# Message stage: the one-hot comparison row moves into PSUM beside the edge-weight products, and the pipelines of the vector and tensor engines are reordered to suit

A Trainium2 kernel in raw Bass, reviewed for correctness before it was run.

## The reference

~~~python
import numpy as np
import jax
import jax.numpy as jnp
def _softmax(x, axis=-1):
    return jax.nn.softmax(x, axis=axis)
def _gelu(x):
    return jax.nn.gelu(x, approximate=True)
def _silu(x):
    return jax.nn.silu(x)
def _sigmoid(x):
    return jax.nn.sigmoid(x)
def _layernorm(x, axis=-1, eps=1e-05):
    m = jnp.mean(x, axis=axis, keepdims=True)
    v = jnp.var(x, axis=axis, keepdims=True)
    return (x - m) / jnp.sqrt(v + eps)
def _scatter_add(tgt, idx, src, axis=0):
    return tgt.at[idx].add(src)
def _segment_sum(src, seg, n):
    return jax.ops.segment_sum(src, seg, n)
kernel_name = 'mk_gnn_resnorm_d2_gnn_r8_ef4315'
def setup_inputs(seed: int=0):
    np.random.seed(seed)
    _w = jnp.asarray
    def _rec_inputs():
        import jax
        import jax.numpy as jnp
        _gk = jax.random.key(seed)
        x = -0.0003713 + 1 * jax.random.normal(jax.random.fold_in(_gk, 1), (12500, 128), jnp.float32)
        _s = jax.random.randint(jax.random.fold_in(_gk, 2), (200000,), 0, 12500, jnp.int32)
        _d = jax.random.randint(jax.random.fold_in(_gk, 3), (200000,), 0, 12500, jnp.int32)
        _loop = jnp.arange(12500, dtype=jnp.int32)
        src = jnp.concatenate([_s, _d, _loop])
        dst = jnp.concatenate([_d, _s, _loop])
        _o = jnp.argsort(dst, stable=True)
        src = src[_o]
        dst = dst[_o]
        edge_attr_64 = 0.000189758 + 1.00013 * jax.random.normal(jax.random.fold_in(_gk, 12), (412500, 64), jnp.float32)
        return (x, src, dst, edge_attr_64)
    x, src, dst, edge_attr_64 = _rec_inputs()
    def _L0_gnn_setup():
        import jax, jax.numpy as jnp
        import numpy as np
        NUM_STEPS = 1
        def _seg_mean(vals, idx, num_nodes):
            s = jax.ops.segment_sum(vals, idx, num_segments=num_nodes)
            cnt = jax.ops.segment_sum(jnp.ones((vals.shape[0],), vals.dtype), idx, num_segments=num_nodes)
            return s / jnp.maximum(cnt, 1.0)[:, None]
        def _gru_cell(a, h, w_ih, w_hh, b_ih, b_hh):
            gi = a @ w_ih.T + b_ih
            gh = h @ w_hh.T + b_hh
            H = h.shape[1]
            i_r, i_z, i_n = (gi[:, :H], gi[:, H:2 * H], gi[:, 2 * H:])
            h_r, h_z, h_n = (gh[:, :H], gh[:, H:2 * H], gh[:, 2 * H:])
            r = jax.nn.sigmoid(i_r + h_r)
            z = jax.nn.sigmoid(i_z + h_z)
            n = jnp.tanh(i_n + r * h_n)
            return (1.0 - z) * n + z * h
        key = jax.random.key(seed)
        ks = jax.random.split(key, 8)
        N, E, H = (12500, 80000, 128)
        sc = 1.0 / np.sqrt(H)
        feat = jax.random.normal(ks[0], (N, H), jnp.float32)
        src = jax.random.randint(ks[1], (E,), 0, N, jnp.int32)
        dst = jax.random.randint(ks[2], (E,), 0, N, jnp.int32)
        W_in = jax.random.normal(ks[3], (H, H), jnp.float32) * sc
        W_out = jax.random.normal(ks[4], (H, H), jnp.float32) * sc
        w_ih = jax.random.normal(ks[5], (3 * H, 2 * H), jnp.float32) * sc
        w_hh = jax.random.normal(ks[6], (3 * H, H), jnp.float32) * sc
        return {'feat': feat, 'src': src, 'dst': dst, 'W_in': W_in, 'b_in': jnp.zeros((H,), jnp.float32), 'W_out': W_out, 'b_out': jnp.zeros((H,), jnp.float32), 'w_ih': w_ih, 'w_hh': w_hh, 'b_ih': jnp.zeros((3 * H,), jnp.float32), 'b_hh': jnp.zeros((3 * H,), jnp.float32)}
    _L0_gnn_all = _L0_gnn_setup()
    _L0_gnn_in = {k: v for k, v in _L0_gnn_all.items() if k in ('W_in', 'b_in', 'W_out', 'b_out', 'w_ih', 'w_hh', 'b_ih', 'b_hh')}
    del _L0_gnn_all
    def _L1_gnn_setup():
        import jax, jax.numpy as jnp
        import numpy as np
        N = 6250
        E = 100000
        D = 128
        BOND = 64
        key = jax.random.key(seed)
        ks = jax.random.split(key, 8)
        h = jax.random.normal(ks[0], (N, D), dtype=jnp.float32)
        edge_index = jax.random.randint(ks[1], (2, E), 0, N, dtype=jnp.int64)
        bond_emb = jax.random.normal(ks[2], (E, BOND), dtype=jnp.float32)
        lim1 = 1.0 / np.sqrt(2 * D + BOND)
        W1 = jax.random.uniform(ks[3], (2 * D + BOND, D), minval=-lim1, maxval=lim1, dtype=jnp.float32)
        b1 = jnp.zeros((D,), dtype=jnp.float32)
        lim2 = 1.0 / np.sqrt(D)
        W2 = jax.random.uniform(ks[4], (D, D), minval=-lim2, maxval=lim2, dtype=jnp.float32)
        b2 = jnp.zeros((D,), dtype=jnp.float32)
        lim3 = 1.0 / np.sqrt(BOND)
        Wa = jax.random.uniform(ks[5], (BOND, 1), minval=-lim3, maxval=lim3, dtype=jnp.float32)
        ba = jnp.zeros((1,), dtype=jnp.float32)
        return {'h': h, 'edge_index': edge_index, 'bond_emb': bond_emb, 'W1': W1, 'b1': b1, 'W2': W2, 'b2': b2, 'Wa': Wa, 'ba': ba}
    _L1_gnn_all = _L1_gnn_setup()
    _L1_gnn_in = {k: v for k, v in _L1_gnn_all.items() if k in ('W1', 'b1', 'W2', 'b2', 'Wa', 'ba')}
    del _L1_gnn_all
    return {'x': x, 'src': src, 'dst': dst, 'edge_attr_64': edge_attr_64, 'L0_gnn_W_in': _L0_gnn_in['W_in'], 'L0_gnn_b_in': _L0_gnn_in['b_in'], 'L0_gnn_W_out': _L0_gnn_in['W_out'], 'L0_gnn_b_out': _L0_gnn_in['b_out'], 'L0_gnn_w_ih': _L0_gnn_in['w_ih'], 'L0_gnn_w_hh': _L0_gnn_in['w_hh'], 'L0_gnn_b_ih': _L0_gnn_in['b_ih'], 'L0_gnn_b_hh': _L0_gnn_in['b_hh'], 'L1_gnn_W1': _L1_gnn_in['W1'], 'L1_gnn_b1': _L1_gnn_in['b1'], 'L1_gnn_W2': _L1_gnn_in['W2'], 'L1_gnn_b2': _L1_gnn_in['b2'], 'L1_gnn_Wa': _L1_gnn_in['Wa'], 'L1_gnn_ba': _L1_gnn_in['ba']}
def reference(x, src, dst, edge_attr_64, L0_gnn_W_in, L0_gnn_b_in, L0_gnn_W_out, L0_gnn_b_out, L0_gnn_w_ih, L0_gnn_w_hh, L0_gnn_b_ih, L0_gnn_b_hh, L1_gnn_W1, L1_gnn_b1, L1_gnn_W2, L1_gnn_b2, L1_gnn_Wa, L1_gnn_ba):
    import jax
    import jax.numpy as jnp
    def _L0_gnn_ref(feat, src, dst, W_in, b_in, W_out, b_out, w_ih, w_hh, b_ih, b_hh):
        import jax, jax.numpy as jnp
        import numpy as np
        NUM_STEPS = 1
        def _seg_mean(vals, idx, num_nodes):
            s = jax.ops.segment_sum(vals, idx, num_segments=num_nodes)
            cnt = jax.ops.segment_sum(jnp.ones((vals.shape[0],), vals.dtype), idx, num_segments=num_nodes)
            return s / jnp.maximum(cnt, 1.0)[:, None]
        def _gru_cell(a, h, w_ih, w_hh, b_ih, b_hh):
            gi = a @ w_ih.T + b_ih
            gh = h @ w_hh.T + b_hh
            H = h.shape[1]
            i_r, i_z, i_n = (gi[:, :H], gi[:, H:2 * H], gi[:, 2 * H:])
            h_r, h_z, h_n = (gh[:, :H], gh[:, H:2 * H], gh[:, 2 * H:])
            r = jax.nn.sigmoid(i_r + h_r)
            z = jax.nn.sigmoid(i_z + h_z)
            n = jnp.tanh(i_n + r * h_n)
            return (1.0 - z) * n + z * h
        N = feat.shape[0]
        h = feat
        for _ in range(NUM_STEPS):
            feat_in = h @ W_in.T + b_in
            feat_out = h @ W_out.T + b_out
            a_in = _seg_mean(feat_in[src], dst, N)
            a_out = _seg_mean(feat_out[dst], src, N)
            a = jnp.concatenate((a_in, a_out), axis=1)
            h = _gru_cell(a, h, w_ih, w_hh, b_ih, b_hh)
        return h
    def _L1_gnn_ref(h, edge_index, bond_emb, W1, b1, W2, b2, Wa, ba):
        import jax, jax.numpy as jnp
        import numpy as np
        N = 6250
        E = 100000
        D = 128
        BOND = 64
        row, col = (edge_index[0], edge_index[1])
        bond_weights = jax.nn.sigmoid(bond_emb @ Wa + ba)
        messages = jnp.concatenate([h[row], h[col], bond_emb], axis=-1)
        messages = jax.nn.relu(messages @ W1 + b1) @ W2 + b2
        messages = messages * bond_weights
        h_new = jax.ops.segment_sum(messages, row, num_segments=h.shape[0])
        return h + h_new
    edge_index = jnp.stack([src, dst])
    x = _layernorm(x + _L0_gnn_ref(x, src, dst, L0_gnn_W_in, L0_gnn_b_in, L0_gnn_W_out, L0_gnn_b_out, L0_gnn_w_ih, L0_gnn_w_hh, L0_gnn_b_ih, L0_gnn_b_hh), axis=-1)
    x = _layernorm(x + _L1_gnn_ref(x, edge_index, edge_attr_64, L1_gnn_W1, L1_gnn_b1, L1_gnn_W2, L1_gnn_b2, L1_gnn_Wa, L1_gnn_ba), axis=-1)
    return x
_drawn_inputs = setup_inputs
def setup_inputs(seed=0):
    import zlib
    import numpy as np
    out = dict(_drawn_inputs(seed))
    spreads = {'L0_gnn_b_in': (0.0, 0.285),
     'L0_gnn_b_out': (0.0, 0.287),
     'L0_gnn_b_ih': (0.0, 0.316),
     'L0_gnn_b_hh': (0.0, 0.491),
     'L1_gnn_b1': (0.0, 0.1),
     'L1_gnn_b2': (0.0, 0.1)}
    factors = {}
    for name, (base, spread) in spreads.items():
        noise = np.random.default_rng([zlib.crc32(name.encode()), seed]).standard_normal(out[name].shape)
        drawn = base * np.exp(spread * noise) if base else spread * noise
        out[name] = jnp.asarray(drawn.astype(out[name].dtype))
    for name, factor in factors.items():
        out[name] = (out[name] * factor).astype(out[name].dtype)
    return out
~~~

## The kernel before

This version passed the check below.

Parts that the change does not touch are left out, as marked.

~~~python
import concourse.bass as bass
from concourse import mybir
import numpy as np
F32 = mybir.dt.float32
I32 = mybir.dt.int32
BF16 = mybir.dt.bfloat16
ALU = mybir.AluOpType
ACT = mybir.ActivationFunctionType
AXX = mybir.AxisListType.X
P = 128
N, D, E, BOND = 12500, 128, 412500, 64
NB = -(-N // P)
NPAD = NB * P
LAST = N - (NB - 1) * P
HU, HV = 13, 8
BK = HU * HV
TP = 125
TT = E // TP
assert TP * TT == E and BK >= NB
RING = 16
HALF = RING // 2
QUAD = 4
TURNS = -(-(E // P + NB) // RING)
SLOTS = TURNS * RING
assert SLOTS >= (E + NB * (P - 1)) // P
SG = 27
SCOLS = P * SG
assert SCOLS >= SLOTS + RING
HS = SLOTS // 2
SIDE = HS * P
A_TURNS, B_TURNS = 112, 110
S_TURNS = A_TURNS + B_TURNS
assert A_TURNS * RING >= (SIDE + NB * (P - 1)) // P
assert B_TURNS * RING >= (E - SIDE + 2 * NB * (P - 1)) // P
SG_S = A_TURNS * RING // P
S_COLS = 2 * P * SG_S
assert S_COLS >= S_TURNS * RING + RING
QW = 4
QUADROWS = QW * P
QPS = 5
QSTEPS = HS // HALF
QSIDE = QSTEPS // 2 * QPS
assert QSIDE >= (SIDE + NB * (QUADROWS - 1)) // QUADROWS
assert QSIDE >= (E - SIDE + NB * (P - 1) + NB * (QUADROWS - 1)) // QUADROWS
SG_Q = 5
Q_COLS = QSIDE + P * SG_Q
assert P * SG_Q >= QSIDE + QPS
MIX = 16
assert MIX >= HALF + QPS and (QSTEPS + 1) * MIX <= S_COLS
HC, CG = 110, 5
HSTEPS = TT // HC
assert HSTEPS * HC == TT and HSTEPS % 2 == 0 and HC % CG == 0 and CG * HU <= P
PT = 10
PIECES = 3 * D
XW = PIECES // 2
HEAD = 2
IDS = HEAD + BOND
XS = IDS + 2
REC = XS + D + 1
WIN = REC - IDS
SRC_NONE, DST_NONE = NB * P, 16000
COPIES = 5
PACKET = 11
STRIPES = 4
assert E % (COPIES * STRIPES * PACKET) == 0
SPARTS = 4
assert TURNS % SPARTS == 0
XSLOTS = 7
WHOLE = TP // 16 * 16
RINGW = 10528
GROUPS_D, B_GROUP, PLANES = SG * P // HALF, HS // HALF, 7
SRC_HI, SRC_LO, GATHER, LOCAL, BUCKET, SRC, DST = range(PLANES)
TRIO = 3
assert SG % TRIO == 0 and TRIO * P <= 512
GRPS = 4
DEEP = GRPS * HALF
LOOK = 2 * GRPS
# ... lines 78 to 104 left out
class Core:
    def __init__(self, nc, ins, out):
        self.nc, self.ins, self.out = nc, ins, out
        def sb(name, shape, dt=F32):
            return nc.alloc_sbuf_tensor(name, shape, dt)
# ... lines 110 to 141 left out
        self.bank = [nc.alloc_psum_tensor(f"bank{n}", [P, 512], F32) for n in range(8)]
        self.iota_p = self.bank[7][:, 0:P]
        def dram(name, shape, dt=F32):
            return nc.dram_tensor(name, shape, dt).ap()
# ... lines 146 to 160 left out
        self.s_copy = [nc.alloc_semaphore(f"bonds_copied{k}") for k in range(COPIES)]
        self.s_xpad = nc.alloc_semaphore("x_padded_out")
        self.s_w = nc.alloc_semaphore("weights_in")
        self.s_acc0 = nc.alloc_semaphore("sums_zeroed")
    def part(self, first, words):
        return self.ring[:, first:first + words]
    def sem(self, name):
        self.stage_sems.append(self.nc.alloc_semaphore(name))
# ... lines 169 to 177 left out
def load_constants_and_count(c):
# ... lines 179 to 203 left out
    with nc.Block() as block:
# ... lines 205 to 223 left out
        def _(act):
            act.dma_start(c.consts[:, :], ins["consts"]).then_inc(s_const, 16)
            for n, name, width, part in ((W_IN, "W_in", D, P), (W_OUT, "W_out", D, P), (W_IH1, "w_ih1", 3 * D, P),
                                         (W_IH2, "w_ih2", 3 * D, P), (W_HH, "w_hh", 3 * D, P), (W_1A, "W1a", D, P),
                                         (W_1B, "W1b", D, P), (W_2, "W2", D, P), (W_1C, "W1c", D, BOND)):
                act.dma_start(c.weight(n, width, part), ins[name]).then_inc(c.s_w, 16)
            act.dma_start(c.w[0:BOND, W_A * D:W_A * D + 1], ins["Wa"]).then_inc(c.s_w, 16)
            for n, name, width in ((B_IH, "b_ih", 3 * D), (B_HH, "b_hh", 3 * D), (B_1, "b1", D)):
                act.dma_start(c.rows[0:1, n * D:n * D + width], ins[name]).then_inc(c.s_w, 16)
            act.dma_start(c.b2[:, :], ins["b2"].to_broadcast([P, D])).then_inc(c.s_w, 16)
            act.dma_start(c.ba[:, :], ins["ba"].to_broadcast([P, 1])).then_inc(c.s_w, 16)
            act.wait_ge(s_pads, 1)
            for edges in c.edges:
                act.dma_start(edges[SIDE:SIDE + QUADROWS, :].rearrange("(p k) r -> p k r", k=QW),
                             blank.unsqueeze(1).to_broadcast([P, QW, REC])).then_inc(s_out, 16)
            act.dma_start(c.bond_d[E:E + P, :], blank_x[:, 0:BOND]).then_inc(s_out, 16)
            act.dma_start(c.x_pad[N:NPAD, :], blank_x[0:NPAD - N, :]).then_inc(s_out, 16)
# ... lines 241 to 254 left out
        def _(dve):
# ... lines 256 to 264 left out
            nc.vector.tensor_copy(c.ident_b[:, :], c.ident).then_inc(s_z, 1)
            nc.vector.tensor_copy(c.iota_b[:, :], c.iota).then_inc(s_z, 1)
            dve.wait_ge(s_ids[1], 32)
            with dve.Fori(0, HSTEPS // 2) as i:
                step.loop(i, 4)
                for n in range(2):
# ... lines 271 to 274 left out
                    for dig, hot, width in ((digits[0], us[n], HU), (digits[1], vs[n], HV)):
                        nc.vector.tensor_tensor(
                            hot, dig.unsqueeze(2).to_broadcast([TP, HC, width]),
                            c.iota[0:TP, 0:width].unsqueeze(1).to_broadcast([TP, HC, width]),
                            ALU.is_equal).then_inc(s_dig, 1)
                    dve.wait_ge(s_dig, 4 * i + 2 * n + 2)
            step.end(HSTEPS // 2)
# ... lines 282 to 376 left out
S_STARTS, S_BLOCKS, D_STARTS, D_BLOCKS = 0, 32, 64, 96
def sort_by_dst(c):
# ... lines 379 to 394 left out
    TU = TT // PT
    with nc.Block() as block:
# ... lines 397 to 401 left out
        def _(dve):
            unsorted = nc.vector.value_load(c.flag[0:1, 0:1], min_val=0, max_val=E)
            with dve.If(unsorted > 0):
                step = Chain(dve, s_step)
                dve.wait_ge(s_run, 16)
                with dve.Fori(0, TU) as i:
# ... lines 408 to 412 left out
                    for k in range(PT):
                        step.link(nc.vector.tensor_scalar(hi_i, pair[:, k, 1:2], 7, None, ALU.logical_shift_right))
                        step.link(nc.vector.tensor_copy(hi, hi_i))
                        nc.vector.tensor_scalar(hot, c.iota_b[0:TP, 0:NB], hi, None, ALU.is_equal).then_inc(s_h, 1)
                        dve.wait_ge(s_rank, i * PT + k + 1)
                        step.link(nc.vector.tensor_tensor(tmp, ranks, run, ALU.add))
# ... lines 419 to 434 left out
        def _(pool):
            unsorted = nc.gpsimd.value_load(c.flag[0:1, 0:1], min_val=0, max_val=E)
            with pool.If(unsorted > 0):
                with pool.Fori(0, TU) as i:
# ... lines 439 to 443 left out
                    for k in range(PT):
                        pool.wait_ge(s_pos, i * PT + k + 1)
                        pool.sem_inc(s_go, 1)
                        pool.indirect_dma_start(
                            out=c.ids_d, out_offset=bass.IndirectOffsetOnAxis(ap=pos[:, k:k + 1], axis=0),
                            in_=pair[:, k, :], in_offset=None).then_inc(s_sc[k], 16)
                        pool.indirect_dma_start(
                            out=c.bond_d, out_offset=bass.IndirectOffsetOnAxis(ap=pos[:, k:k + 1], axis=0),
# ... lines 452 to 460 left out
def list_ids_by_slot(c):
# ... lines 462 to 464 left out
    STEPS, W = SG // TRIO, TRIO * P
# ... lines 466 to 544 left out
def sum_in_first(c):
# ... lines 546 to 552 left out
    PAIRS, BANKS, W = HALF // 2, 4, D + 1
    TURNS_P = B_GROUP // LOOK
# ... lines 555 to 570 left out
    with nc.Block() as block:
# ... lines 572 to 595 left out
        def _(dve):
            nc.vector.tensor_copy(c.iota_p, c.iota).then_inc(s_ready, 1)
            nc.vector.memset(gath[:, :, D:W], 1.0).then_inc(s_zero, 1)
            nc.vector.memset(c.p3_x[:, NB - 1:NB + 1, :], 0.0).then_inc(s_zero, 1)
            dve.wait_ge(s_zero, 2)
            dve.wait_ge(s_ready, 1)
            def mark(i, g, ahead=0):
# ... lines 603 to 605 left out
                nc.vector.tensor_tensor(hot[g % 2], local.unsqueeze(2).to_broadcast([P, HALF, P]),
                                        c.iota_p.unsqueeze(1).to_broadcast([P, HALF, P]), ALU.is_equal).then_inc(s_hot, 1)
                dve.wait_ge(s_digits_read, u + 1)
                for hot_d, plane, width in ((his[g % 2], SRC_HI, HU), (los[g % 2], SRC_LO, HV)):
                    for s in range(2):
                        digit = ids[g][:, plane + 4 * s, :].bitcast(I32)
                        nc.vector.tensor_tensor(hot_d[:, s, :, :], digit.unsqueeze(2).to_broadcast([P, HALF, width]),
                                                c.iota_p[:, 0:width].unsqueeze(1).to_broadcast([P, HALF, width]),
                                                ALU.is_equal).then_inc(s_digits, 1)
            def turn(i):
                for g in range(LOOK):
# ... lines 617 to 638 left out
        def _(act):
            act.wait_ge(s_zero, 2)
            act.dma_start(c.p3_x[:, 0:NB - 1, :], c.ins["x"][0:(NB - 1) * P, :].rearrange("(b p) d -> p b d", p=P)).then_inc(s_x, 16)
            act.dma_start(c.p3_x[0:LAST, NB - 1, :], c.ins["x"][(NB - 1) * P:N, :]).then_inc(s_x, 16)
            act.dma_start(c.x_pad[0:N, :], c.ins["x"]).then_inc(c.s_xpad, 16)
            aside = nc.scalar.value_load(c.flag[0:1, 1:2], min_val=0, max_val=E + P)
            for k in range(COPIES):
                rows_k = E // COPIES
                into = c.bond_d[bass.ds(aside + k * rows_k, rows_k), :]
                act.dma_start(into.rearrange("(s a r) b -> a s (r b)", s=STRIPES, r=PACKET),
                              c.ins["bond"][k * rows_k:(k + 1) * rows_k, :].rearrange(
                                  "(s a r) b -> a s (r b)", s=STRIPES, r=PACKET)).then_inc(c.s_copy[k], 16)
            act.wait_ge(s_x, 32)
            act.wait_ge(c.s_xpad, 16)
        @block.gpsimd
# ... lines 654 to 668 left out
        def _(pe):
# ... lines 670 to 687 left out
            with pe.Fori(0, TURNS_P) as i:
                for g in range(LOOK):
                    u = i * LOOK + g
                    count(u, g)
                    pe.wait_ge(s_hot, u + 1)
                    for r in range(PAIRS):
                        pe.wait_ge(s_acc, u * HALF + (2 * r + 2))
# ... lines 695 to 708 left out
def sort_records(c):
# ... lines 710 to 736 left out
    with nc.Block() as block:
# ... lines 738 to 777 left out
        def _(dve):
            nc.vector.memset(rec[:, :, REC - 1], 1.0).then_inc(s_first, 1)
            dve.wait_ge(s_first, 1)
            def decode(i, g, ahead=0):
# ... lines 782 to 784 left out
                nc.vector.tensor_tensor(hot[g % 2], ids[g][:, 0, :].unsqueeze(2).to_broadcast([P, HALF, P]),
                                        c.iota_p.unsqueeze(1).to_broadcast([P, HALF, P]), ALU.is_equal).then_inc(s_hot, 1)
                nc.vector.tensor_tensor(hist[g % 2], ids[g][:, 1, :].bitcast(I32).unsqueeze(2).to_broadcast([P, HALF, BK1]),
                                        c.iota_p[:, 0:BK1].unsqueeze(1).to_broadcast([P, HALF, BK1]),
                                        ALU.is_equal).then_inc(s_hot, 1)
            def place(i, q):
                g, ks = q // 2, slice(QUAD * q, QUAD * (q + 1))
# ... lines 792 to 807 left out
        def _(pe):
# ... lines 809 to 819 left out
            def turn_hot(i, q):
                pe.wait_ge(s_hot, i * QUADS + (2 * (q // 2) + 1))
                pe.wait_ge(s_tc, i * QUADS + (q + 1))
                for j in range(QUAD):
                    last = nc.tensor.transpose(turned[q % 2][:, j, :], hot[q // 2 % 2][:, QUAD * q % HALF + j, :], c.ident_b[:, :])
                last.then_inc(s_t, 1)
            def rank(i, q):
                pe.wait_ge(s_hot, i * QUADS + (2 * (q // 2) + 2))
                for j in range(QUAD):
                    last = count(c.before, j, q)
# ... lines 830 to 832 left out
            def catch_up(i, q):
                pe.wait_ge(s_read, i * DEEP + QUAD * (q + 1))
                for j in range(QUAD):
                    count(c.after, j, q)
                    if j:
                        add_total(0, j, j, q)
            def find(i, q):
                blocks = slot_values(c, mybir.EngineType.PE, D_BLOCKS, i * DEEP + QUAD * q, QUAD)
                pe.wait_ge(s_tc, i * QUADS + (q + 3))
                pe.wait_ge(s_xv, i * (2 * QUADS) + 2 * (q + 1))
                for j in range(QUAD):
                    x = c.p3_x[:, bass.ds(blocks[j], 1), :].rearrange("p o d -> p (o d)")
                    last = nc.tensor.matmul(found[q % 2][:, j, :], hot_t[q % 2][:, j, :], x, start=True, stop=True,
                                            skip_group_check=True)
                last.then_inc(s_x, 1)
            pe.sem_inc(s_tc, 2)
            turn_hot(0, 0)
# ... lines 850 to 859 left out
        def _(act):
# ... lines 861 to 864 left out
            with act.Fori(0, TURNS_R) as i:
                for q in range(QUADS):
                    copy_hot(i + (q + 1) // QUADS, (q + 1) % QUADS)
                    ks = slice(QUAD * q, QUAD * (q + 1))
                    for k in range(QUAD * q, QUAD * (q + 1)):
                        act.wait_ge(s_bond[k], 16 * i + 16)
                    act.wait_ge(s_hot, i * QUADS + (2 * (q // 2) + 2))
                    both = rec[:, ks, 0:2 * IDS].rearrange("p k (h w) -> p k h w", h=2)[:, :, :, 0:2]
                    nc.scalar.copy(both, ids[q // 2][:, 2:4, QUAD * q % HALF:QUAD * q % HALF + QUAD]
                                   .rearrange("p j k -> p k j").unsqueeze(2).to_broadcast([P, QUAD, 2, 2])).then_inc(s_xv, 1)
                    act.wait_ge(s_x, i * QUADS + (q + 1))
                    nc.scalar.copy(rec[:, ks, XS:XS + D], found[q % 2]).then_inc(s_xv, 1)
        @block.gpsimd
# ... lines 878 to 891 left out
def sum_rest(c):
# ... lines 893 to 898 left out
    PAIRS, IN_BANKS, W = HALF // 2, 2, D + 1
    GROUPS = ((0, 3), (3, QPS))
# ... lines 901 to 912 left out
    with nc.Block() as block:
# ... lines 914 to 940 left out
        def _(dve):
# ... lines 942 to 945 left out
            def prepare_in(i, g, ahead=0):
                a, b = g % 2 * HALF, (g % 2 + 1) * HALF
                dve.wait_ge(s_ids[g], 16 * i + (16 * ahead + 16))
                nc.vector.tensor_tensor(hot_in[:, a:b, :], ids[g][:, 1, :].unsqueeze(2).to_broadcast([P, HALF, P]),
                                        c.iota_p.unsqueeze(1).to_broadcast([P, HALF, P]), ALU.is_equal).then_inc(s_hot_in, 1)
            def prepare_out(i, g, h, ahead=0):
                a, b = GROUPS[h]
# ... lines 953 to 958 left out
                nc.vector.tensor_tensor(hot_out[:, a * QW:b * QW, :], lo.unsqueeze(2).to_broadcast([P, (b - a) * QW, P]),
                                        c.iota_p.unsqueeze(1).to_broadcast([P, (b - a) * QW, P]),
                                        ALU.is_equal).then_inc(s_hot_out, 1)
            def add_in(u, r, blocks):
                dve.wait_ge(s_agg_in, u * PAIRS + (GRPS * PAIRS + r + 1))
# ... lines 964 to 1048 left out
def node_update(c):
# ... lines 1050 to 1059 left out
    W = D + 1
# ... lines 1061 to 1083 left out
    FOUR = 4
    G = -(-NB // FOUR)
# ... lines 1086 to 1096 left out
    TURN, TURNS_N = 2 * XSLOTS, NB // (2 * XSLOTS)
    with nc.Block() as block:
# ... lines 1099 to 1140 left out
        def _(dve):
# ... lines 1142 to 1151 left out
            for k, sums in enumerate((c.acc, c.sum_out)):
                nc.vector.tensor_scalar(has[:, :, :, k], sums[:, :, D:W].to_broadcast([P, NB + 1, 3]), 1.0, None,
                                        ALU.min).then_inc(s_rc, 1)
            step.wait()
# ... lines 1156 to 1173 left out
            def gru(i, j):
# ... lines 1175 to 1183 left out
                dve.wait_ge(s_y, b + 1)
                dve.sem_inc(s_go, 1)
                step.link(nc.vector.bn_stats(st, y))
                dve.sem_inc(s_go, 1)
                step.link(nc.vector.bn_aggr(st2, st))
                nc.vector.tensor_copy(flat(mv[:, bass.ds(b, 1), :]), st2).then_inc(s_var, 1)
# ... lines 1190 to 1213 left out
        def _(pe):
            pe.wait_ge(c.s_w, 15 * 16)
            pe.wait_ge(s_zero, 4)
            pe.wait_ge(s_col, 32)
            nc.tensor.matmul(c.bank[0][:, 0:3 * D], c.weight(W_IN), c.weight(W_IH1, 3 * D), start=True, stop=True)
            nc.tensor.matmul(c.bank[1][:, 0:3 * D], c.weight(W_OUT), c.weight(W_IH2, 3 * D), start=True, stop=True)
            nc.tensor.matmul(c.bank[2][:, 0:3 * D], col_in, c.weight(W_IH1, 3 * D), start=True, stop=False,
                             skip_group_check=True)
            nc.tensor.matmul(c.bank[2][:, 0:3 * D], col_out, c.weight(W_IH2, 3 * D), start=False, stop=False,
                             skip_group_check=True)
            nc.tensor.matmul(c.bank[2][:, 0:2 * D], third, row(B_HH, 2 * D), start=False, stop=False,
                             skip_group_check=True)
            nc.tensor.matmul(c.bank[2][:, 0:3 * D], third, row(B_IH, 3 * D), start=False, stop=True,
                             skip_group_check=True)
            nc.tensor.matmul(c.bank[3][:, 0:D], third, row(B_HH + 2), start=True, stop=True).then_inc(s_fold, 1)
            def transposes(i, j):
# ... lines 1230 to 1246 left out
            def gate(i, j):
# ... lines 1248 to 1251 left out
                nc.tensor.matmul(gates[n][:, 0:3 * D], in_t, c.weight(W_IH1, 3 * D), start=True, stop=False,
                                 skip_group_check=True)
                nc.tensor.matmul(gates[n][:, 0:3 * D], out_t, c.weight(W_IH2, 3 * D), start=False, stop=False,
                                 skip_group_check=True)
                nc.tensor.matmul(gates[n][:, 0:2 * D], x_t, c.weight(W_HH, 2 * D), start=False, stop=False,
                                 skip_group_check=True)
                nc.tensor.matmul(gates[n][:, 0:3 * D], has_t[n], rows9[:, 0:3 * D], start=False, stop=True,
                                 skip_group_check=True)
                nc.tensor.matmul(cand[n][:, 0:D], x_t, c.weight(W_HH + 2), start=True, stop=False)
                nc.tensor.matmul(cand[n][:, 0:D], has_t[n], rows9[:, 3 * D:4 * D], start=False,
# ... lines 1262 to 1270 left out
            def transpose(g):
# ... lines 1272 to 1276 left out
                last.then_inc(s_ht, 1)
            def products(g):
                pe.wait_ge(s_htc, g + 1)
                if g >= 2:
                    pe.wait_ge(s_high, g - 1)
                    pe.wait_ge(s_q, g - 1)
                to_p, to_q = c.bank[2 + g % 2], c.bank[4 + g % 2]
                nc.tensor.matmul(by_block(to_p, g), c.ones[0:3, :], b1_rows.unsqueeze(1).to_broadcast([3, len(blocks(g)), D]),
                                 start=True, stop=False, skip_group_check=True)
                for k in range(len(blocks(g))):
                    cols = slice(k * D, (k + 1) * D)
                    nc.tensor.matmul(to_p[:, cols], hT[g % 2][:, cols], c.weight(W_1A), start=False,
                                     stop=(k == len(blocks(g)) - 1), skip_group_check=True)
                    last = nc.tensor.matmul(to_q[:, cols], hT[g % 2][:, cols], c.weight(W_1B), start=True, stop=True,
                                            skip_group_check=True)
                last.then_inc(s_pq, 1)
            transpose(0)
            for g in range(G):
                if g + 1 < G:
                    transpose(g + 1)
                products(g)
        @block.scalar
        def _(act):
            def scale(b, n):
                act.wait_ge(s_t, b + 1)
                for to, sums, rc in ((m_in[n], c.acc, rc_in), (m_out[n], c.sum_out, rc_out)):
                    nc.scalar.activation(to, flat(sums[:, bass.ds(b, 1), 0:D]), ACT.Copy,
                                         scale=rc[:, bass.ds(b, 1)]).then_inc(s_mean, 1)
            def copy(b, n):
# ... lines 1306 to 1329 left out
                gate(TURNS_N - 1, j, TURN - 1 - j)
            act.wait_ge(s_var, NB + 2)
            nc.scalar.activation(rstd, rstd, ACT.Sqrt).then_inc(s_std, 1)
            def copy_h(g):
                act.wait_ge(s_ht, g + 1)
                if g >= 2:
                    act.wait_ge(s_pq, g - 1)
                nc.scalar.copy(hT[g % 2][:, 0:size(g)], turned[g % 2][:, 0:size(g)]).then_inc(s_htc, 1)
            def take_products(g):
                act.wait_ge(s_pq, g + 1)
                nc.scalar.copy(those(c.p3_x, g), by_block(c.bank[2 + g % 2], g)).then_inc(s_high, 1)
                if g >= 2:
                    act.wait_ge(s_qout[g % 2], 16 * (g // 2))
                nc.scalar.copy(q[g % 2][:, 0:size(g)], c.bank[4 + g % 2][:, 0:size(g)]).then_inc(s_q, 1)
            copy_h(0)
            for g in range(G):
                if g + 1 < G:
                    copy_h(g + 1)
                take_products(g)
def messages(c):
    nc, ins = c.nc, c.ins
    OCTS, PAIR, BANKS_M = 4, 2 * BOND, ((0, 3), (3, 6), (6, HALF))
    s_zero, s_wide, s_ld, s_g = c.sem("m_zeroed"), c.sem("m_wide_in"), c.sems("m_loaded", OCTS), c.sems("m_gathered", OCTS)
    s_idx, s_lo, s_hot, s_t, s_tc = (c.sem("m_index"), c.sem("m_local"), c.sem("m_onehot"), c.sem("m_transposed"),
                                     c.sem("m_t_copied"))
    s_x, s_pre, s_w, s_msg, s_agg, s_acc = (c.sem("m_pre_done"), c.sem("m_pre_added"), c.sem("m_weights"), c.sem("m_msg"),
                                            c.sem("m_sum_done"), c.sem("m_added"))
    s_go = c.sem("m_go")
    EW, TURNS_M = HEAD + BOND, S_TURNS * RING // (OCTS * HALF)
    ALL = 16 * HALF
    beyond = c.p3_flat[:, (NB + 1) * D:(NB + 1) * XW]
    gath = [beyond[:, g * HALF * D:(g + 1) * HALF * D].rearrange("p (k d) -> p k d", d=D) for g in range(OCTS)]
    top = OCTS * HALF * D
    msg = [beyond[:, top + n * HALF * (D + 1):top + (n + 1) * HALF * (D + 1)].rearrange("p (k d) -> p k d", d=D + 1)
           for n in range(2)]
    assert top + 2 * HALF * (D + 1) <= (NB + 1) * (XW - D)
    edge = [c.part(g * HALF * EW, HALF * EW).rearrange("p (k r) -> p k r", r=2 * EW) for g in range(OCTS)]
    top = OCTS * HALF * EW
    onehot = [c.part(top + g * HALF * P, HALF * P).rearrange("p (k d) -> p k d", d=P) for g in range(OCTS)]
    top += OCTS * HALF * P
    hot_t = [c.part(top + n * HALF * P, HALF * P).rearrange("p (k d) -> p k d", d=P) for n in range(2)]
    top += 2 * HALF * P
    bond_t = [c.part(top + n * HALF // 2 * P, HALF // 2 * P).rearrange("p (k d) -> p k d", d=P) for n in range(2)]
    top += HALF * P
    wide = c.part(top, 2 * D)
    wide_a = c.part(top + 2 * D, 2)
    assert top + 2 * D + 2 <= RINGW
    lo = [c.small[:, 8 * g:8 * g + 8] for g in range(OCTS)]
    gidx = [c.small[:, 64 + 8 * g:72 + 8 * g].bitcast(I32) for g in range(OCTS)]
    t_bank = c.bank[0][:, :].bitcast(BF16).rearrange("p (k d) -> p k d", d=P)
    b_bank = c.bank[1][:, :].rearrange("p (k d) -> p k d", d=P)
    x_bank, w_bank, sums = c.bank[2:4], c.bank[4][:, 0:HALF], c.bank[5:8]
    X_0, T_0, TC_0, PRE_0, W_0, MSG_0, AGG_0, ACC_0 = 4, OCTS, 2, 2, 1, OCTS * HALF, 6, HALF
    with nc.Block() as block:
        @block.sync
        def _(sp):
            sp.wait_ge(s_zero, 4)
            for n in range(2):
                sp.dma_start(wide[n * BOND:(n + 1) * BOND, n * D:(n + 1) * D], ins["W1c"]).then_inc(s_wide, 16)
                with nc.allow_non_contiguous_dma(reason="one value per partition"):
                    sp.dma_start(wide_a[n * BOND:(n + 1) * BOND, n:n + 1], ins["Wa"]).then_inc(s_wide, 16)
            for edges, first, last in ((c.edges[0], 0, A_TURNS // 2), (c.edges[1], A_TURNS // 2, TURNS_M + 1)):
                with sp.Fori(first, last) as i:
                    for g in range(OCTS):
                        m = i * OCTS + g
                        starts = slot_values(c, mybir.EngineType.SP, S_STARTS, m * HALF, HALF)
                        sp.wait_ge(s_t, m + (T_0 - OCTS + 1))
                        for k in range(HALF):
                            first_w = k % 2 * HEAD
                            sp.dma_start(edge[g][:, k // 2, k % 2 * EW:(k % 2 + 1) * EW],
                                         edges[bass.ds(starts[k], P), first_w:first_w + EW]).then_inc(s_ld[g], 16)
            for g in range(OCTS):
                sp.wait_ge(s_ld[g], ALL * (TURNS_M + 1))
        @block.vector
        def _(dve):
            nc.vector.memset(c.acc[:, :, :], 0.0).then_inc(s_zero, 1)
            nc.vector.memset(c.p3_x[:, NB, :], 0.0).then_inc(s_zero, 1)
            nc.vector.memset(wide, 0.0).then_inc(s_zero, 1)
            nc.vector.memset(wide_a, 0.0).then_inc(s_zero, 1)
            dve.wait_ge(s_zero, 4)
            def ids_of(g, n):
                return edge[g][:, :, n:2 * EW:2 * EW - HEAD]
            def find(i, g, ahead=0):
                dve.wait_ge(s_ld[g], ALL * i + ALL * (ahead + 1))
                nc.vector.tensor_scalar(gidx[g].rearrange("p (k h) -> p k h", h=2), ids_of(g, 1), float(N - 1), None,
                                        ALU.min).then_inc(s_idx, 1)
                local = lo[g].rearrange("p (k h) -> p k h", h=2)
                block = c.blk_s[:, bass.ds(i * (OCTS * HALF) + (ahead * OCTS + g) * HALF, HALF)]
                nc.vector.tensor_tensor(local, ids_of(g, 0), block.rearrange("p (k h) -> p k h", h=2),
                                        ALU.subtract).then_inc(s_lo, 1)
            def mark_src(i, g, ahead=0):
                dve.wait_ge(s_lo, i * OCTS + (ahead * OCTS + g + 1))
                nc.vector.tensor_tensor(onehot[g], lo[g].unsqueeze(2).to_broadcast([P, HALF, P]),
                                        c.iota.unsqueeze(1).to_broadcast([P, HALF, P]), ALU.is_equal).then_inc(s_hot, 1)
            def add_gathered(i, g, ahead=0):
                for q in range(2):
                    dve.wait_ge(s_x, i * (2 * OCTS) + (X_0 + 2 * (ahead * OCTS + g) + q + 1))
                    dve.wait_ge(s_g[g], ALL * i + ALL * (ahead + 1))
                    rows = gath[g][:, QUAD * q:QUAD * (q + 1), :]
                    nc.vector.tensor_tensor(rows, x_bank[q][:, :].rearrange("p (k d) -> p k d", d=D), rows,
                                            ALU.add).then_inc(s_pre, 1)
            def add_sums(i, g):
                blocks = slot_values(c, mybir.EngineType.DVE, S_BLOCKS, i * (OCTS * HALF) + g * HALF, HALF)
                for r, (a, b) in enumerate(BANKS_M):
                    dve.wait_ge(s_agg, i * (3 * OCTS) + (AGG_0 + 3 * g + r + 1))
                    for k in range(a, b):
                        dst = c.acc[:, bass.ds(blocks[k], 1), :].rearrange("p o d -> p (o d)")
                        dve.wait_ge(s_acc, i * (OCTS * HALF) + (ACC_0 + g * HALF + k))
                        nc.vector.tensor_tensor(dst, sums[r][:, (k - a) * (D + 1):(k - a + 1) * (D + 1)], dst,
                                                ALU.add).then_inc(s_acc, 1)
            for g in range(3):
                find(0, g)
            for g in range(2):
                mark_src(0, g)
            add_gathered(0, 0)
            with dve.Fori(0, TURNS_M) as i:
                for g in range(OCTS):
                    mark_src(i, (g + 2) % OCTS, (g + 2) // OCTS)
                    find(i, (g + 3) % OCTS, (g + 3) // OCTS)
                    add_gathered(i, (g + 1) % OCTS, (g + 1) // OCTS)
                    add_sums(i, g)
            dve.wait_ge(s_acc, ACC_0 + S_TURNS * RING)
        @block.gpsimd
        def _(pool):
            def gather(i, g):
                pool.wait_ge(s_idx, i * OCTS + (g + 1))
                pool.wait_ge(s_msg, i * (OCTS * HALF) + (MSG_0 - OCTS * HALF + HALF * (g + 1)))
                pool.wait_ge(s_x, i * (2 * OCTS) + (X_0 - 2 + 2 * g))
                pool.sem_inc(s_go, 1)
                for k in range(HALF):
                    pool.indirect_dma_start(
                        out=gath[g][:, k, :], out_offset=None, in_=c.q_dram,
                        in_offset=bass.IndirectOffsetOnAxis(ap=gidx[g][:, k:k + 1], axis=0),
                    ).then_inc(s_g[g], 16)
            with pool.Fori(0, TURNS_M) as i:
                for g in range(OCTS):
                    gather(i, g)
            gather(TURNS_M, 0)
        @block.tensor
        def _(pe):
            for sem, first in ((s_x, X_0), (s_t, T_0), (s_tc, TC_0), (s_pre, PRE_0), (s_w, W_0), (s_msg, MSG_0),
                               (s_agg, AGG_0), (s_acc, ACC_0)):
                pe.sem_inc(sem, first)
            pe.wait_ge(s_zero, 4)
            pe.wait_ge(s_wide, 64)
            def transposes(i, g, ahead=0):
                m = ahead * OCTS + g
                pe.wait_ge(s_hot, i * OCTS + (m + 1))
                pe.wait_ge(s_tc, i * (2 * OCTS) + (TC_0 + 2 * m))
                pe.wait_ge(s_ld[g], ALL * i + ALL * (ahead + 1))
                for k in range(HALF):
                    hot = onehot[g][:, k, :].bitcast(BF16).rearrange("p (d h) -> p d h", h=2)[:, :, 1]
                    nc.tensor.transpose(t_bank[:, k, :], hot, c.ident_b[:, :])
                for k in range(HALF // 2):
                    last = nc.tensor.transpose(b_bank[:, k, :], edge[g][:, k, HEAD:HEAD + 2 * BOND], c.ident)
                last.then_inc(s_t, 1)
            def products(i, g, ahead=0):
                m, n = ahead * OCTS + g, g % 2
                pe.wait_ge(s_tc, i * (2 * OCTS) + (TC_0 + 2 * m + 2))
                pe.wait_ge(s_w, i * OCTS + (W_0 + m))
                for q in range(2):
                    blocks = slot_values(c, mybir.EngineType.PE, S_BLOCKS, i * (OCTS * HALF) + (m * HALF + QUAD * q), QUAD)
                    pe.wait_ge(s_pre, i * (2 * OCTS) + (PRE_0 + 2 * m - 1 + q))
                    for r in range(2):
                        pair = 2 * q + r
                        nc.tensor.matmul(w_bank[:, 2 * pair:2 * pair + 2], bond_t[n][:, pair, :], wide_a, start=True,
                                         stop=True, skip_group_check=True)
                        nc.tensor.matmul(x_bank[q][:, r * 2 * D:(r + 1) * 2 * D], bond_t[n][:, pair, :], wide,
                                         start=True, stop=False, skip_group_check=True)
                        for j in range(2 * r, 2 * r + 2):
                            p = c.p3_x[:, bass.ds(blocks[j], 1), :].rearrange("p o d -> p (o d)")
                            last = nc.tensor.matmul(x_bank[q][:, j * D:(j + 1) * D], hot_t[n][:, QUAD * q + j, :], p,
                                                    start=False, stop=True, skip_group_check=True)
                    last.then_inc(s_x, 1)
            def sum_up(i, g):
                for r, (a, b) in enumerate(BANKS_M):
                    pe.wait_ge(s_acc, i * (OCTS * HALF) + (ACC_0 - HALF + g * HALF + b))
                    pe.wait_ge(s_msg, i * (OCTS * HALF) + (MSG_0 + g * HALF + b))
                    for k in range(a, b):
                        last = nc.tensor.matmul(sums[r][:, (k - a) * (D + 1):(k - a + 1) * (D + 1)], onehot[g][:, k, :],
                                                msg[g % 2][:, k, :], start=True, stop=True, skip_group_check=True)
                    last.then_inc(s_agg, 1)
            transposes(0, 0)
            transposes(0, 1)
            products(0, 0)
            with pe.Fori(0, TURNS_M) as i:
                for g in range(OCTS):
                    transposes(i, (g + 2) % OCTS, (g + 2) // OCTS)
                    products(i, (g + 1) % OCTS, (g + 1) // OCTS)
                    sum_up(i, g)
        @block.scalar
        def _(act):
            def copies(i, g, ahead=0):
                m, n = ahead * OCTS + g, g % 2
                act.wait_ge(s_t, i * OCTS + (T_0 + m + 1))
                act.wait_ge(s_x, i * (2 * OCTS) + (X_0 - 2 + 2 * m))
                nc.scalar.copy(hot_t[n], t_bank).then_inc(s_tc, 1)
                nc.scalar.copy(bond_t[n], b_bank).then_inc(s_tc, 1)
            def message(i, g):
                n = g % 2
                act.wait_ge(s_agg, i * (3 * OCTS) + (AGG_0 - 3 + 3 * g))
                act.wait_ge(s_x, i * (2 * OCTS) + (X_0 + 2 * g + 2))
                nc.scalar.activation(msg[n][:, :, D], w_bank, ACT.Sigmoid, bias=c.ba[:, :]).then_inc(s_w, 1)
                act.wait_ge(s_w, i * OCTS + (W_0 + g + 1))
                for q in range(2):
                    act.wait_ge(s_pre, i * (2 * OCTS) + (PRE_0 + 2 * g + q + 1))
                    for k in range(QUAD * q, QUAD * (q + 1)):
                        nc.scalar.activation(msg[n][:, k, 0:D], gath[g][:, k, :], ACT.Relu,
                                             scale=msg[n][:, k, D:D + 1]).then_inc(s_msg, 1)
            copies(0, 0)
            copies(0, 1)
            with act.Fori(0, TURNS_M) as i:
                for g in range(OCTS):
                    message(i, g)
                    copies(i, (g + 2) % OCTS, (g + 2) // OCTS)
def finish(c):
    nc = c.nc
    FOUR, CHUNK = 4, 5
    GROUPS_F = -(-NB // FOUR)
    CHUNKS = GROUPS_F // CHUNK
    assert CHUNKS * CHUNK == GROUPS_F
    HB = 14
    s_h, s_t, s_tc, s_m = c.sems("f_h_in", NB // HB), c.sem("f_turned"), c.sem("f_turned_copied"), c.sem("f_products")
    s_a, s_y, s_st, s_ag = c.sem("f_added"), c.sem("f_y"), c.sem("f_stats"), c.sem("f_moments")
    s_var, s_std, s_rec, s_nm = c.sem("f_var"), c.sem("f_std"), c.sem("f_rstd"), c.sem("f_shift")
    s_o, s_out = c.sem("f_norm"), c.sem("f_out")
    y = c.p3_flat[:, 0:NB * D].rearrange("p (b d) -> p b d", d=D)
    sums_t = [c.part(n * FOUR * P, FOUR * P) for n in range(2)]
    top = 2 * FOUR * P
# ... lines 1559 to 1566 left out
    with nc.Block() as block:
# ... lines 1568 to 1581 left out
        def _(pe):
# ... lines 1583 to 1590 left out
            for g in range(GROUPS_F):
# ... lines 1592 to 1594 left out
                for j, b in enumerate(blocks(g)):
                    last = nc.tensor.matmul(product[g % 4][:, j * D:(j + 1) * D], sums_t[g % 2][:, j * P:(j + 1) * P],
                                            c.weight(W_2), start=True, stop=True, skip_group_check=True)
                last.then_inc(s_m, 1)
                if g + 2 < GROUPS_F:
# ... lines 1600 to 1688 left out
def kernel(x, src, dst, edge_attr_64, L0_gnn_W_in, L0_gnn_b_in, L0_gnn_W_out, L0_gnn_b_out, L0_gnn_w_ih,
# ... lines 1690 to 1709 left out
    for name, array in arrays.items():
        given[f"in_{name}"] = np.ascontiguousarray(array)
        ins[name] = nc.dram_tensor(f"in_{name}", array.shape, mybir.dt.from_np(array.dtype), kind="ExternalInput").ap()
    out = nc.dram_tensor("out_0", (N, D), F32, kind="ExternalOutput").ap()
# ... lines 1714 to 1716 left out
~~~

## The change

The vector engine builds source one-hots against a row 0..127. The change puts a copy of that row in spare columns of PSUM bank 4, so that the comparison takes only one input from SBUF. Bank 4 also holds the edge-weight products, so those matmuls move to the end of `products` under a new semaphore `s_wx`. Each comparison is then placed between the sigmoid of one group and the weight products of the next. One-hots and ids are prepared one group further ahead, and the tensor engine issues products before transposes.

~~~diff
--- before.py
+++ after.py
@@ -1353,9 +1353,9 @@
     s_idx, s_lo, s_hot, s_t, s_tc = (c.sem("m_index"), c.sem("m_local"), c.sem("m_onehot"), c.sem("m_transposed"),
                                      c.sem("m_t_copied"))
     s_x, s_pre, s_w, s_msg, s_agg, s_acc = (c.sem("m_pre_done"), c.sem("m_pre_added"), c.sem("m_weights"), c.sem("m_msg"),
                                             c.sem("m_sum_done"), c.sem("m_added"))
-    s_go = c.sem("m_go")
+    s_go, s_wx = c.sem("m_go"), c.sem("m_weights_done")
     EW, TURNS_M = HEAD + BOND, S_TURNS * RING // (OCTS * HALF)
     ALL = 16 * HALF
     beyond = c.p3_flat[:, (NB + 1) * D:(NB + 1) * XW]
     gath = [beyond[:, g * HALF * D:(g + 1) * HALF * D].rearrange("p (k d) -> p k d", d=D) for g in range(OCTS)]
@@ -1377,14 +1377,14 @@
     lo = [c.small[:, 8 * g:8 * g + 8] for g in range(OCTS)]
     gidx = [c.small[:, 64 + 8 * g:72 + 8 * g].bitcast(I32) for g in range(OCTS)]
     t_bank = c.bank[0][:, :].bitcast(BF16).rearrange("p (k d) -> p k d", d=P)
     b_bank = c.bank[1][:, :].rearrange("p (k d) -> p k d", d=P)
-    x_bank, w_bank, sums = c.bank[2:4], c.bank[4][:, 0:HALF], c.bank[5:8]
+    x_bank, w_bank, sums, iota_w = c.bank[2:4], c.bank[4][:, 0:HALF], c.bank[5:8], c.bank[4][:, P:2 * P]
     X_0, T_0, TC_0, PRE_0, W_0, MSG_0, AGG_0, ACC_0 = 4, OCTS, 2, 2, 1, OCTS * HALF, 6, HALF
     with nc.Block() as block:
         @block.sync
         def _(sp):
-            sp.wait_ge(s_zero, 4)
+            sp.wait_ge(s_zero, 5)
             for n in range(2):
                 sp.dma_start(wide[n * BOND:(n + 1) * BOND, n * D:(n + 1) * D], ins["W1c"]).then_inc(s_wide, 16)
                 with nc.allow_non_contiguous_dma(reason="one value per partition"):
                     sp.dma_start(wide_a[n * BOND:(n + 1) * BOND, n:n + 1], ins["Wa"]).then_inc(s_wide, 16)
@@ -1405,9 +1405,10 @@
             nc.vector.memset(c.acc[:, :, :], 0.0).then_inc(s_zero, 1)
             nc.vector.memset(c.p3_x[:, NB, :], 0.0).then_inc(s_zero, 1)
             nc.vector.memset(wide, 0.0).then_inc(s_zero, 1)
             nc.vector.memset(wide_a, 0.0).then_inc(s_zero, 1)
-            dve.wait_ge(s_zero, 4)
+            nc.vector.tensor_copy(iota_w, c.iota).then_inc(s_zero, 1)
+            dve.wait_ge(s_zero, 5)
             def ids_of(g, n):
                 return edge[g][:, :, n:2 * EW:2 * EW - HEAD]
             def find(i, g, ahead=0):
                 dve.wait_ge(s_ld[g], ALL * i + ALL * (ahead + 1))
@@ -1419,9 +1420,9 @@
                                         ALU.subtract).then_inc(s_lo, 1)
             def mark_src(i, g, ahead=0):
                 dve.wait_ge(s_lo, i * OCTS + (ahead * OCTS + g + 1))
                 nc.vector.tensor_tensor(onehot[g], lo[g].unsqueeze(2).to_broadcast([P, HALF, P]),
-                                        c.iota.unsqueeze(1).to_broadcast([P, HALF, P]), ALU.is_equal).then_inc(s_hot, 1)
+                                        iota_w.unsqueeze(1).to_broadcast([P, HALF, P]), ALU.is_equal).then_inc(s_hot, 1)
             def add_gathered(i, g, ahead=0):
                 for q in range(2):
                     dve.wait_ge(s_x, i * (2 * OCTS) + (X_0 + 2 * (ahead * OCTS + g) + q + 1))
                     dve.wait_ge(s_g[g], ALL * i + ALL * (ahead + 1))
@@ -1441,13 +1442,17 @@
                 find(0, g)
             for g in range(2):
                 mark_src(0, g)
             add_gathered(0, 0)
+            dve.wait_ge(s_w, W_0 + 1)
+            mark_src(0, 2)
+            find(0, 3)
             with dve.Fori(0, TURNS_M) as i:
                 for g in range(OCTS):
-                    mark_src(i, (g + 2) % OCTS, (g + 2) // OCTS)
-                    find(i, (g + 3) % OCTS, (g + 3) // OCTS)
                     add_gathered(i, (g + 1) % OCTS, (g + 1) // OCTS)
+                    dve.wait_ge(s_w, i * OCTS + (W_0 + g + 2))
+                    mark_src(i, (g + 3) % OCTS, (g + 3) // OCTS)
+                    find(i, g, 1)
                     add_sums(i, g)
             dve.wait_ge(s_acc, ACC_0 + S_TURNS * RING)
         @block.gpsimd
         def _(pool):
@@ -1469,9 +1474,9 @@
         def _(pe):
             for sem, first in ((s_x, X_0), (s_t, T_0), (s_tc, TC_0), (s_pre, PRE_0), (s_w, W_0), (s_msg, MSG_0),
                                (s_agg, AGG_0), (s_acc, ACC_0)):
                 pe.sem_inc(sem, first)
-            pe.wait_ge(s_zero, 4)
+            pe.wait_ge(s_zero, 5)
             pe.wait_ge(s_wide, 64)
             def transposes(i, g, ahead=0):
                 m = ahead * OCTS + g
                 pe.wait_ge(s_hot, i * OCTS + (m + 1))
@@ -1485,23 +1490,26 @@
                 last.then_inc(s_t, 1)
             def products(i, g, ahead=0):
                 m, n = ahead * OCTS + g, g % 2
                 pe.wait_ge(s_tc, i * (2 * OCTS) + (TC_0 + 2 * m + 2))
-                pe.wait_ge(s_w, i * OCTS + (W_0 + m))
                 for q in range(2):
                     blocks = slot_values(c, mybir.EngineType.PE, S_BLOCKS, i * (OCTS * HALF) + (m * HALF + QUAD * q), QUAD)
                     pe.wait_ge(s_pre, i * (2 * OCTS) + (PRE_0 + 2 * m - 1 + q))
                     for r in range(2):
                         pair = 2 * q + r
-                        nc.tensor.matmul(w_bank[:, 2 * pair:2 * pair + 2], bond_t[n][:, pair, :], wide_a, start=True,
-                                         stop=True, skip_group_check=True)
                         nc.tensor.matmul(x_bank[q][:, r * 2 * D:(r + 1) * 2 * D], bond_t[n][:, pair, :], wide,
                                          start=True, stop=False, skip_group_check=True)
                         for j in range(2 * r, 2 * r + 2):
                             p = c.p3_x[:, bass.ds(blocks[j], 1), :].rearrange("p o d -> p (o d)")
                             last = nc.tensor.matmul(x_bank[q][:, j * D:(j + 1) * D], hot_t[n][:, QUAD * q + j, :], p,
                                                     start=False, stop=True, skip_group_check=True)
                     last.then_inc(s_x, 1)
+                pe.wait_ge(s_w, i * OCTS + (W_0 + m))
+                pe.wait_ge(s_hot, i * OCTS + (m + 2))
+                for pair in range(HALF // 2):
+                    last = nc.tensor.matmul(w_bank[:, 2 * pair:2 * pair + 2], bond_t[n][:, pair, :], wide_a, start=True,
+                                            stop=True, skip_group_check=True)
+                last.then_inc(s_wx, 1)
             def sum_up(i, g):
                 for r, (a, b) in enumerate(BANKS_M):
                     pe.wait_ge(s_acc, i * (OCTS * HALF) + (ACC_0 - HALF + g * HALF + b))
                     pe.wait_ge(s_msg, i * (OCTS * HALF) + (MSG_0 + g * HALF + b))
@@ -1513,23 +1521,25 @@
             transposes(0, 1)
             products(0, 0)
             with pe.Fori(0, TURNS_M) as i:
                 for g in range(OCTS):
+                    products(i, (g + 1) % OCTS, (g + 1) // OCTS)
                     transposes(i, (g + 2) % OCTS, (g + 2) // OCTS)
-                    products(i, (g + 1) % OCTS, (g + 1) // OCTS)
                     sum_up(i, g)
         @block.scalar
         def _(act):
             def copies(i, g, ahead=0):
                 m, n = ahead * OCTS + g, g % 2
                 act.wait_ge(s_t, i * OCTS + (T_0 + m + 1))
                 act.wait_ge(s_x, i * (2 * OCTS) + (X_0 - 2 + 2 * m))
+                if m >= 2:
+                    act.wait_ge(s_wx, i * OCTS + (m - 1))
                 nc.scalar.copy(hot_t[n], t_bank).then_inc(s_tc, 1)
                 nc.scalar.copy(bond_t[n], b_bank).then_inc(s_tc, 1)
             def message(i, g):
                 n = g % 2
                 act.wait_ge(s_agg, i * (3 * OCTS) + (AGG_0 - 3 + 3 * g))
-                act.wait_ge(s_x, i * (2 * OCTS) + (X_0 + 2 * g + 2))
+                act.wait_ge(s_wx, i * OCTS + (g + 1))
                 nc.scalar.activation(msg[n][:, :, D], w_bank, ACT.Sigmoid, bias=c.ba[:, :]).then_inc(s_w, 1)
                 act.wait_ge(s_w, i * OCTS + (W_0 + g + 1))
                 for q in range(2):
                     act.wait_ge(s_pre, i * (2 * OCTS) + (PRE_0 + 2 * g + q + 1))
~~~

## The check

The check is the build for the chip, then a run in the instruction-level simulator with its race detector on. The run must end, and the outputs must be finite and agree with the reference within bounds. The ways it can end:

A. it passes
B. a data race: two accesses to the same memory (SBUF, PSUM or DRAM) that nothing orders, a PSUM bank conflict among them
C. a semaphore race: a wait that different increments can meet, or an increment or clear that is not ordered with a wait and can change what the wait sees
D. deadlock or hang: instructions wait on each other for ever, whether the build finds the cycle, the simulator stops, or the run times out
E. NaN or inf turns up in an output or on the way
F. wrong values: finite, but they differ from the reference by more than the check allows
G. a read of memory that was never written or still holds another tile's data, or an access out of bounds
H. the build refuses the kernel: no space, an operand or instruction that the hardware rules do not allow, or a check of the builder such as low-precision accumulation
I. the chip stops the program with an error

## The review, before the run

Number the groups m = 4i + g. TURNS_M = 222·16 // 32 = 111, so the loops' own groups are m = 0..443.

**Bank 4 (riskiest sharing).** The vector engine reads `iota_w`, the tensor engine writes `w_bank`, and the scalar engine reads `w_bank`. The Trainium skill's PSUM page says any two engines in one bank and quadrant collide, even at disjoint columns, so all three must be ordered.
- `pe.wait_ge(s_hot, i * OCTS + (m + 2))` puts the weight products of m after `mark_src(m+1)`.
- `act.wait_ge(s_wx, i * OCTS + (g + 1))` puts sigmoid(m) after those products.
- The new vector wait on `s_w` puts `mark_src(m+2)` after sigmoid(m).
- The cycle is strict: sigmoid(m), mark(m+2), weights(m+1), sigmoid(m+1). No two accesses overlap.
- `start=True` clears written-bits, not data, so `iota_w` survives. The first copy is covered by `s_zero` 5 on SP, vector and tensor engines.

**SBUF reuse.**
- `onehot`: `mark_src(m+3)` overwrites the slot of m−1. `add_sums(m-1)` came earlier on the same engine and waited for every `s_agg` of that group. Safe.
- `lo`: `find(m+4)` waits for reload m+4, which needs `transposes(m)`, and that waited for `mark_src(m)`. Safe.
- `gidx`: `find(m+4)` follows `add_gathered(m)`, which waited for all gathers of m. Safe.
- `bond_t`, `hot_t`: `copies(m)` waits for the x products of m−2 (`s_x`) and the weight products of m−2 (`s_wx >= m-1`). Safe.
- `msg`: sigmoid(m) still waits for `sum_up(m-2)`. Safe.
- `edge`: reload m needs `transposes(m-4)`, which implies mark and find of m−4. Safe.
- `find` now reaches m = 447. SP loads turns 0..111, and the `blk_s` slice would end at 3584 = S_COLS, assuming `blk_s` is that wide.

**Start-up.** Sigmoid(0) needs `s_wx` 1, which needs `s_hot` 2; both marks precede it. `dve.wait_ge(s_w, W_0 + 1)` is met by sigmoid(0). Group 1's weights then need `s_hot` 3, given by `mark_src(0, 2)`. No cycle here. In steady state, vector trip g needs sigmoid(g+1). That needs weights(g+1), `transposes(g+2)`, `copies(g+2)` and `sum_up(g-1)`, none of which depends on later vector work.

**Counts at the end of the loop.** `s_w` has two sources: the tensor engine's initial `W_0` = 1, and one increment per `message`. The scalar engine calls `message(i, g)` only inside `act.Fori(0, TURNS_M)`, so 444 times, with no message after the loop. The highest value `s_w` reaches is 445.

The vector engine waits in every step on `dve.wait_ge(s_w, i * OCTS + (W_0 + g + 2))`. At i = 110, g = 3 this is 440 + 1 + 3 + 2 = 446. That value means sigmoid(444), for the look-ahead group beyond the end. The tensor engine does run `products` for 444: its waits are `s_w >= 445` and `s_hot >= 446`, and both are met. Nobody runs `message` for 444.

The vector engine therefore stops in its last step, before `mark_src`, `find` and `add_sums(443)`. The other engines can finish their streams, but the block cannot end. The old code had no vector wait on `s_w`, and its look-ahead waits ended on work that the tensor engine and gather queue really did. The same wait at g = 2 asks for 445, which is reached, so only the final step of the stage fails.

Shapes, dtypes and the single PSUM input of `tensor_tensor` are legal. Numerics are unchanged.

The least trustworthy place is the vector engine's `s_w` wait in the final trip: it needs 446 and at most 445 arrives.

Chances: A 3%, B 3%, C 1%, D 90%, E 0.5%, F 0.5%, G 1%, H 0.5%, I 0.5%.

Forecast: D.

## The result

The version deadlocked.

~~~text
DeadlockException: Deadlock detected!
simulate(): machine quiescent with 5 timeline(s) still parked — deadlock:
  core 0 I-15621: parked on SemWait { wait: SyncWait { sync_type: semaphore, id: 125, ant_name: Some("m_weights"), wait_mode: sem_ge_reg, wait_value: None, wait_reg: Some("DVE_tmp_15484") }, receive_overhead_ns: 11 }
  core 0 I-16810: parked on SemWait { wait: SyncWait { sync_type: semaphore, id: 97, ant_name: Some("barrier_Pool_Activation_PE_DVE_SP_release"), wait_mode: sem_ge_imm, wait_value: Some(1), wait_reg: None }, receive_overhead_ns: 4 }
  core 0 I-16812: parked on SemWait { wait: SyncWait { sync_type: semaphore, id: 97, ant_name: Some("barrier_Pool_Activation_PE_DVE_SP_release"), wait_mode: sem_ge_imm, wait_value: Some(1), wait_reg: None }, receive_overhead_ns: 12 }
  core 0 I-16816: parked on SemWait { wait: SyncWait { sync_type: semaphore, id: 97, ant_name: Some("barrier_Pool_Activation_PE_DVE_SP_release"), wait_mode: sem_ge_imm, wait_value: Some(1), wait_reg: None }, receive_overhead_ns: 0 }
  core 0 I-16818: parked on SemWait { wait: SyncWait { sync_type: semaphore, id: 96, ant_name: Some("barrier_Pool_Activation_PE_DVE_SP_gather"), wait_mode: sem_ge_imm, wait_value: Some(4), wait_reg: None }, receive_overhead_ns: 8 }
  The program has branches, so an instruction said to be still to come may never run.
  Core 0: DVE is stuck at I-15621 (RegisterAlu, just before kernel.py:1423): m_weights (Sem125) is 445 and must be >= 446. Everything found on this core that adds to it has run; PE I-15931 (EventSemaphore) is the last in program order.
  Core 0: PE is stuck at I-16812 (EventSemaphore): barrier_Pool_Activation_PE_DVE_SP_release (Sem97) is 0 and must be >= 1. PL I-16819 (EventSemaphore, just before kernel.py:1697) would add 4, but comes 1 instruction after I-16818, where PL is stuck; 3 more instructions would add to it.
  Core 0: SP is stuck at I-16816 (EventSemaphore): barrier_Pool_Activation_PE_DVE_SP_release (Sem97) is 0 and must be >= 1. PL I-16819 (EventSemaphore, just before kernel.py:1697) would add 4, but comes 1 instruction after I-16818, where PL is stuck; 3 more instructions would add to it.
  Core 0: PL is stuck at I-16818 (EventSemaphore, just before kernel.py:1697): barrier_Pool_Activation_PE_DVE_SP_gather (Sem96) is 3 and must be >= 4. DVE I-16813 (Drain) would add 1, but comes 37 instructions after I-15621, where DVE is stuck; 12 more instructions would add to it.
[cut]
~~~

## The repair

A later version passed the same check. Against the failing version:

~~~diff
--- before.py
+++ after.py
@@ -1546,18 +1546,21 @@
                     for k in range(QUAD * q, QUAD * (q + 1)):
                         nc.scalar.activation(msg[n][:, k, 0:D], gath[g][:, k, :], ACT.Relu,
                                              scale=msg[n][:, k, D:D + 1]).then_inc(s_msg, 1)
             copies(0, 0)
             copies(0, 1)
             with act.Fori(0, TURNS_M) as i:
                 for g in range(OCTS):
                     message(i, g)
                     copies(i, (g + 2) % OCTS, (g + 2) // OCTS)
+            act.wait_ge(s_agg, AGG_0 + 3 * OCTS * TURNS_M - 3)
+            act.wait_ge(s_wx, TURNS_M * OCTS + 1)
+            nc.scalar.activation(msg[0][:, :, D], w_bank, ACT.Sigmoid, bias=c.ba[:, :]).then_inc(s_w, 1)
 def finish(c):
     nc = c.nc
     FOUR, CHUNK = 4, 5
     GROUPS_F = -(-NB // FOUR)
     CHUNKS = GROUPS_F // CHUNK
     assert CHUNKS * CHUNK == GROUPS_F
     HB = 14
     s_h, s_t, s_tc, s_m = c.sems("f_h_in", NB // HB), c.sem("f_turned"), c.sem("f_turned_copied"), c.sem("f_products")
     s_a, s_y, s_st, s_ag = c.sem("f_added"), c.sem("f_y"), c.sem("f_stats"), c.sem("f_moments")
~~~

## Why

**The fault.** The vector engine's new wait in the loop asks for one more increment of `s_w` than the stage makes:

`dve.wait_ge(s_w, i * OCTS + (W_0 + g + 2))`

Number the groups m = 4i + g. The loops run `TURNS_M` = 222·16 // 32 = 111 turns of `OCTS` = 4, so m = 0..443. With `W_0` = 1 the wait in step m asks for m + 3, which means that the sigmoid of group m + 1 has run.

**The supply.** `s_w` starts at 1, from `pe.sem_inc(sem, first)` at the top of the tensor engine's stream. After that only the sigmoid in `message` adds to it. `message(i, g)` is called only inside `with act.Fori(0, TURNS_M) as i:`, so 444 times. The highest value is 445.

**The demand.** Step 442 asks for 445, which arrives. Step 443 (i = 110, g = 3) asks for 446, the sigmoid of look-ahead group 444. The tensor engine forms the products of group 444 in its own last step. No `message` follows for them.

**How the message comes about.** In code order the wait stands in the vector engine's last step, after `add_gathered` and before the last `mark_src`, `find` and `add_sums`. Every increment of `s_w` stands in the tensor engine's prologue or in the scalar engine's loop, and all of them have run. No engine holds the vector engine back in a cycle; the increment does not exist. The tool says so: "m_weights (Sem125) is 445 and must be >= 446. Everything found on this core that adds to it has run". Within the stage only step 443 asks for 446.

The other parked timelines follow from this one. The vector engine's Drain, which would add to the barrier's gather semaphore, comes 37 instructions after its stuck point. The Pool engine therefore sees 3 of 4 and never releases the engines that wait on `barrier_Pool_Activation_PE_DVE_SP_release`.

**The repair.** The added `nc.scalar.activation(msg[0][:, :, D], w_bank, ACT.Sigmoid, bias=c.ba[:, :]).then_inc(s_w, 1)` supplies the increment from 445 to 446. This line removes the deadlock.

The two waits above it order that sigmoid:

- `act.wait_ge(s_wx, TURNS_M * OCTS + 1)` asks for 445, so the weight products of group 444 have left bank 4.
- `act.wait_ge(s_agg, AGG_0 + 3 * OCTS * TURNS_M - 3)` asks for 6 + 1332 − 3 = 1335. That is 6 + 3·443, so `sum_up` of group 442, the last to read `msg[0]`, has finished.

All the added lines belong to the repair. Nothing later in the stage uses the sigmoid's values.

It is a cure. The last `mark_src` (group 446) really reads `iota_w` in bank 4, and the weight products of group 444 write that bank. The extra sigmoid carries the order from tensor engine to scalar engine to vector engine. Dropping the vector wait in the last step would leave those two accesses unordered, because the `s_x` wait in `add_gathered` comes from products issued before the weight products.

**Not settled.** A plain increment of `s_w` after the `s_wx` wait, or a last step without its look-ahead work, might also serve; neither was run. The deadlocked run does not show whether the last vector step would have been clean, but the later version passed.

## On a chip

Yes: the shortfall is in the program's own semaphore counts, so on a chip the vector engine would wait for ever and the execute would time out. This rests on the code and on the Trainium skill's page "Debugging Trainium Hangs", which lists unsatisfiable semaphore waits among the causes of a kernel hang; no chip run is shown.

## The review in hindsight

The review was right in letter, wait and numbers. The deciding step was to count `s_w` by its sources: "The highest value `s_w` reaches is 445", set against the last step's demand, "At i = 110, g = 3 this is 440 + 1 + 3 + 2 = 446". The tool printed the same two values.

It also asked whether work on group 444 exists on each engine. It found that the tensor engine runs `products` for it and that the scalar engine has no `message` for it. That separated a missing increment from a cycle, which its start-up and steady-state traces had ruled out. Its statement that the other engines finish their streams agrees with the tool, which shows the tensor, SP and Pool engines already at the barrier.

It did not go on to say that the last wait also orders bank 4, so that removing the wait would be no repair. The forecast did not need this.

## What to carry to other kernels

When a pipelined loop gains a wait on another engine's progress, evaluate it in the last step of the last trip and compare it with the total that the producer can ever reach, initial credit included. Where a wait is on a look-ahead group, check engine by engine whether the increment for that group is made at the end, in the producer's own loop or in an epilogue. Before deleting such a wait in the last trip, see what it still orders: here it also kept two engines apart in one PSUM bank, and a matching epilogue on the producer, which keeps that order, was the repair that passed.
